# A change to a kernel

A Trainium2 kernel in raw Bass. Each change is traced through the code before it is run; then its result is given, and at the end why.

## The inputs

From the reference program:

~~~python
kernel_name = 'mk_gnn_preln_d2_gnn_r32_e559c8'
~~~

The reference program's inputs, by name, type and shape:

~~~text
x: float32 [512, 1024]
src: int32 [8192]
dst: int32 [8192]
edge_weight: float32 [8192]
L0_gnn_W_hh: float32 [2048, 1024]
L0_gnn_b_hh: float32 [1024]
L0_gnn_W_oo: float32 [2048, 1024]
L0_gnn_b_oo: float32 [1024]
L0_gnn_W_ho: float32 [2048, 1024]
L0_gnn_b_ho: float32 [1024]
L0_gnn_W_a: float32 [1024, 1]
L0_gnn_b_a: float32 [1]
L0_gnn_W_hn: float32 [2048, 1024]
L0_gnn_b_hn: float32 [1024]
L0_gnn_W_on: float32 [2048, 1024]
L0_gnn_b_on: float32 [1024]
L1_gnn_W: float32 [1024, 1024]
L1_gnn_b: float32 [1024]
~~~

## The kernel

This version passes the check below. Parts that the changes do not touch are left out, as marked.

~~~python
from contextlib import ExitStack
import concourse.bass as bass
from concourse import mybir
from concourse.alu_op_type import AluOpType as ALU
ACT = mybir.ActivationFunctionType
AX = mybir.AxisListType
F32, F32R, BF16, F16 = mybir.dt.float32, mybir.dt.float32r, mybir.dt.bfloat16, mybir.dt.float16
F8, U8, I32 = mybir.dt.float8e4, mybir.dt.uint8, mybir.dt.int32
P = 128
EPS = 1e-5
TINY = 1e-30
BIG = float(2 ** 20)
MARK = 64.0
# ... lines 14 to 19 stand in the diff
    runs.append((T - first, TILE_OO, first - TILE_OO))
    runs.append((T - TILE_OO, TILE_HH, TILE_OO - TILE_HH))
    runs.append((T - TILE_HH, 0, TILE_HH))
    return runs
class Step:
    def __init__(self, eng, sem):
        self.eng, self.sem, self.n = eng, sem, 0
    def __call__(self, ins):
        self.n += 1
        ins.then_inc(self.sem, 1)
        self.eng.wait_ge(self.sem, self.n)
def build(nc, x, src, dst, edge_w, W_hh, b_hh, W_oo, b_oo, W_ho, b_ho, W_a, b_a, W_hn, b_hn, W_on, b_on,
          W_1, b_1, out):
    N, D = x.shape
    E = src.shape[0]
    B, K, T = N // P, D // P, E // P
    H = D // 2
    CT = 8
    NC = T // CT
    CE = CT * P
    RUNS = tile_order(T)
    TE = T - TILE_HH
    kind_of = lambda i: 0 if i < T - TILE_OO else 1
    kinds = [(W_ho, b_ho), (W_oo, b_oo)]
    UNITS = 2 * len(kinds)
    C_TOP = K * UNITS
    C_HH = C_TOP + 2 * K
    C_BOT = C_HH + 2 * K
# ... lines 48 to 53 stand in the diff
        elif C_HH <= c < C_BOT:
            w, row = W_hh, (c - C_HH) * P
        elif c < C_L1:
            bottom = c >= C_BOT
            q, k = (c - (C_BOT if bottom else C_TOP)) // K, c % K
            w, row = (W_hn if bool(q) != bottom else W_on), bottom * D + k * P
        else:
            w, row = W_1, (c - C_L1) * P
        return w[row:row + P, :]
    with ExitStack() as ctx:
        place = [(nc.sbuf_base + 31) // 32 * 32]
        size = {F32: 4, F32R: 4, I32: 4, BF16: 2, F16: 2, U8: 1}
        def sb(name, shape, dt, over=None):
            n = size[dt]
            for d in shape[1:]:
                n *= d
            at = place[0] if over is None else over
            t = nc.alloc_sbuf_tensor_at(name, shape, dt, offset=at)
            if over is None:
                place[0] += (n + 31) // 32 * 32
                assert place[0] <= nc.sbuf_usable_end, (name, place[0])
            return t, at
        def sem(name):
            return ctx.enter_context(nc.semaphore(name))
        banks = ctx.enter_context(nc.psum_tensor("banks", [P, 8 * H], F32))
        bank = [banks[:, i * H:(i + 1) * H] for i in range(8)]
        xf, at = sb("xf", [P, B, D], F32)
        STAGE = 8
        stage, _ = sb("stage", [P, STAGE, H], F32, over=at)
        fT_hi, _ = sb("fT_hi", [P, K, N], F32R)
        fT_lo, _ = sb("fT_lo", [P, K, N], F32R)
        SLOTS = 4
        w_raw, at = sb("w_raw", [P, SLOTS, D], F32)
        out_stage, _ = sb("out_stage", [P, 8, H], F32, over=at)
        w_hi, at = sb("w_hi", [P, 4, D], F32R)
        w_lo, _ = sb("w_lo", [P, 4, D], F32R)
        RING = 4
        pair_size = 2 * (3 + 1) * N * 2
        pick_dst = [sb(f"pick_dst{r}", [P, 2, 3, N], BF16, over=at + r * pair_size)[0] for r in range(RING)]
        pick_src = [sb(f"pick_src{r}", [P, 2, N], BF16, over=at + r * pair_size + 2 * 3 * N * 2)[0]
                    for r in range(RING)]
        member, at = sb("member", [P, B, E], U8)
        hn_hi, _ = sb("hn_hi", [P, B, D], F32R, over=at)
# ... lines 97 to 108 stand in the diff
        masked, _ = sb("masked", [P, CE], U8)
        lift, at = sb("lift", [P, CE], F32)
        tally, _ = sb("tally", [P, E // 2], U8, over=at)
        ids_row, _ = sb("ids_row", [T, 2, P], I32, over=at)
        ids_rowf, _ = sb("ids_rowf", [T, 3, P], F32, over=at + 2 * P * 4)
        e_part, at_e = sb("e_part", [P, 3, T], F32)
        pair_row, _ = sb("pair_row", [1, 3, T // 2], F32, over=at_e)
        nibble, _ = sb("nibble", [1, T // 8, 4], F32, over=at_e + 3 * T // 2 * 4)
        ident, _ = sb("ident", [P, P], F32)
        node_no, _ = sb("node_no", [P, N], F16)
# ... lines 119 to 124 stand in the diff
        tile_lo, _ = sb("tile_lo", [T, 2], F32)
        pair_word, _ = sb("pair_word", [1, T // 8], I32)
        w_col, at = sb("w_col", [P, T, 4], BF16)
        part16, _ = sb("part16", [P, T], BF16)
        rest, _ = sb("rest", [P, T], F32, over=at)
        at_w = at
# ... lines 131 to 136 stand in the diff
        ba_rep, _ = sb("ba_rep", [P, 1], F32)
        ones_f, _ = sb("ones_f", [P, 1], F32)
        nhalf, _ = sb("nhalf", [P, B], F32)
        stats, _ = sb("stats", [P, B, 2, 6], F32)
        mv, _ = sb("mv", [P, B, 2], F32)
        veps, _ = sb("veps", [P, B], F32)
        rstd, _ = sb("rstd", [P, B], F32)
        count, _ = sb("count", [P, B, 2], F32)
        cmax, _ = sb("cmax", [P, B, NC], F32)
        deg_in, _ = sb("deg_in", [P, B], F32)
        deg_out, _ = sb("deg_out", [P, B], F32)
        wsum, _ = sb("wsum", [P, B], F32)
        w_out, _ = sb("w_out", [P, B], F32)
        f_dst, _ = sb("f_dst", [P, B], F32)
        f_src, _ = sb("f_src", [P, B], F32)
        rden, _ = sb("rden", [P, B], F32)
        mx, _ = sb("mx", [P, B], F32)
        mrest, _ = sb("mrest", [P, B], F32)
# ... lines 155 to 160 stand in the diff
        words_ready = sem("words_ready"); x_in = [sem(f"x_in{b}") for b in range(B)]
        ids_in = sem("ids_in"); wa_in = sem("wa_in")
        dst_in = [sem(f"dst_in{s}") for s in range(REPS)]
        bias_in = [sem(f"bias_in{s}") for s in range(2)]
        w_in = [sem(f"w_in{s}") for s in range(SLOTS)]
        stored = [sem(f"stored{s}") for s in range(STAGE)]
        row_in = [sem(f"row_in{s}") for s in range(ROWS)]
        hi_done = sem("hi_done"); lo_done = sem("lo_done"); chunk_used = sem("chunk_used")
        bank_done = sem("bank_done"); evac = sem("evac")
# ... lines 170 to 173 left out
        fT_hi_done = sem("fT_hi_done"); fT_lo_done = sem("fT_lo_done")
        member_done = sem("member_done"); count_done = sem("count_done"); edge_done = sem("edge_done")
# ... lines 176 to 181 left out
        hn_hi_done = sem("hn_hi_done"); hn_lo_done = sem("hn_lo_done")
        z_done = sem("z_done"); x_again = sem("x_again")
        x2_step = sem("x2_step"); t_ready = sem("t_ready"); out_ready = sem("out_ready")
# ... lines 185 to 193 stand in the diff
                else:
                    eng.wait_ge(bank_done, before + max(j, 1))
            elif unit == TOP:
                if j in (1, 7):
                    eng.wait_ge(chunk_used, first + (2 * K if j == 1 else K))
                else:
                    eng.wait_ge(bank_done, before + (j - 1 if j > 1 else 6))
            elif j == (3 if unit == HH else 7):
# ... lines 202 to 223 stand in the diff
        def send_lift(eng, c):
            eng.wait_ge(lift_ready, c + 1)
            for a in range(0, P, 32):
                eng.dma_start(lift_row[c, :, a:a + 32], liftT[a:a + CT, c % 2, :]).then_inc(lift_out, 16)
        def fetch_lift(eng, c):
            eng.wait_ge(lift_out, 16 * 4 * (c + 1))
            eng.wait_ge(count_done, 2 * B)
            if c >= 1:
                eng.wait_ge(max_done, B * c)
            eng.dma_start(lift[:, :], lift_row[c].rearrange("t p -> (t p)").partition_broadcast(P)).then_inc(lift_in, 16)
        block = ctx.enter_context(nc.Block())
        AB = ((0, 0), (0, 1), (1, 0))
        fT, wS, hn, adjT = (fT_hi, fT_lo), (w_hi, w_lo), (hn_hi, hn_lo), (adjT_hi, adjT_lo)
        @block.sync
        def _(sp):
            for b in range(B):
                sp.dma_start(xf[:, b, :], x[b * P:(b + 1) * P, :]).then_inc(x_in[b], 16)
            for a, arr in enumerate((src, dst, edge_w)):
                tgt = ids_row[:, a, :] if a < 2 else ids_rowf[:, a, :]
                for i0, t0, n in RUNS:
                    sp.dma_start(tgt[i0:i0 + n], arr[t0 * P:(t0 + n) * P].rearrange("(t p) -> t p", p=P)).then_inc(ids_in, 16)
# ... lines 245 to 251 stand in the diff
            for c in range(SLOTS):
                load(c)
            sp.dma_start(wa_rep[:, :], W_a.rearrange("d o -> (d o)").partition_broadcast(P)).then_inc(wa_in, 16)
            sp.dma_start(ba_rep[:, :], b_a.partition_broadcast(P)).then_inc(wa_in, 16)
            load_bias(0, b_ho)
# ... lines 257 to 273 stand in the diff
                load(c)
            sp.wait_ge(evac, 8 * UNITS + 8)
            load_bias(4, b_hh)
            for c in range(C_HH + LEAD, C_BOT + SLOTS):
                load(c)
            for c in range(SP_LIFT, NC):
                send_lift(sp, c)
                fetch_lift(sp, c)
            sp.wait_ge(me_done, 1)
            load_bias(5, b_1)
            sp.dma_start(hf[:, :, :], h_row.rearrange("(b p) d -> p b d", p=P)).then_inc(h_back, 16)
            sp.wait_ge(hn_lo_done, B)
            for c in range(C_BOT + SLOTS, C_BOT + K):
                load(c)
            for b in range(B):
                sp.dma_start(hf[:, b, :], x[b * P:(b + 1) * P, :]).then_inc(x_again, 16)
            for c in range(C_BOT + K, C_END):
                load(c)
            for j in range(8):
                m, n = j // 2, j % 2
                sp.wait_ge(out_ready, j + 1)
                sp.dma_start(out[m * P:(m + 1) * P, n * H:(n + 1) * H], out_stage[:, j, :]).then_inc(out_stored, 16)
            sp.wait_ge(out_stored, 16 * 8)
        @block.gpsimd
        def _(pool):
            pool.memset(ident[:, :], 0.0).then_inc(consts2, 1)
            pool.iota(node_no[:, :], [[1, N]], base=0, channel_multiplier=0,
                      allow_small_or_imprecise_dtypes=True).then_inc(consts, 1)
            pool.iota(node_id[:, :], [[P, B]], base=0, channel_multiplier=1,
# ... lines 303 to 307 left out
            pool.affine_select(out=ident[:, :], in_=ident[:, :], compare_op=ALU.not_equal, fill=1.0, base=0,
                               pattern=[[-1, P]], channel_multiplier=1).then_inc(consts, 1)
            pool.wait_ge(consts, 6)
            def power(n, dst_t, src_t, ready, done):
                pool.wait_ge(ready, n)
# ... lines 313 to 341 stand in the diff
                pool.wait_ge(adj_done, T // 2 + pair - (RING - 1))
                t = 2 * pair
                pool.tensor_scalar(pick_src[pair % RING][:, 0, :], node_no[:, :], ids_f[:, 0, t:t + 1], None,
# ... lines 345 to 348 left out
        def _(act):
            def dst_rep_load(c):
                i0 = c * CT
                for p0, t0, n in RUNS:
                    a, z = max(i0, p0), min(i0 + CT, p0 + n)
                    if a < z:
                        t = t0 + a - p0
                        act.dma_start(dst_rep[:, c % REPS, (a - i0) * P:(z - i0) * P],
                                      dst[t * P:(t + z - a) * P].partition_broadcast(P)).then_inc(dst_in[c % REPS], 16)
            def hi(c):
                act.wait_ge(w_in[c % SLOTS], 16 * (c // SLOTS + 1))
                if c >= 4:
                    act.wait_ge(chunk_used, c - 3)
                act.activation(w_hi[:, c % 4, :], w_raw[:, c % SLOTS, :], ACT.Copy).then_inc(hi_done, 1)
# ... lines 363 to 367 left out
            for f in range(K):
                act.wait_ge(hT_ready, f + 1)
                act.activation(fT_hi[:, f, :], bank[f][:, :], ACT.Copy).then_inc(fT_hi_done, 1)
            hi(2)
# ... lines 372 to 385 stand in the diff
                if half or b:
                    act.wait_ge(count_done, half * B + b)
                act.activation(tally[:, :], member[:, b, half * (E // 2):(half + 1) * (E // 2)], ACT.Copy,
                               accum_out=count[:, b, half:half + 1]).then_inc(count_done, 1)
            def high_of_edges(side):
                for g in range(K // 2):
                    act.wait_ge(hhT_ready, side * (K // 2) + g + 1)
                    act.activation(fT_hi[:, 2 * g:2 * g + 2, side * 2 * P:(side + 1) * 2 * P],
                                   bank[4 + g].rearrange("p (f e) -> p f e", f=2), ACT.Copy).then_inc(hh_hi_done, 1)
            sends = {after: c for c, after in enumerate(SEND_AFTER)}
            fetches = {after: c for c, after in enumerate(FETCH_AFTER)}
            for c in range(4, C_BOT):
                if c == C_HH + 4:
                    act.wait_ge(chunk_used, C_HH)
                    high_of_edges(0)
# ... lines 401 to 412 stand in the diff
                    count_nodes(1, c - 20)
                if c in sends:
                    send_lift(act, sends[c])
# ... lines 416 to 418 left out
            def pick(pair, tiles, first_pair):
                slot = pair % RING
                if first_pair + pair >= RING:
                    act.wait_ge(adj_done, first_pair + pair - (RING - 1))
                for r in tiles:
                    t = pair * 2 + r
                    act.activation(pick_src[slot][:, r, :].bitcast(F16), node_no[:, :], ACT.Abs, bias=ids_f[:, 0, t:t + 1],
# ... lines 426 to 428 left out
                part = pick_src[slot][:, tiles[0]:2, :]
                act.activation(part, part.bitcast(F16), ACT.Relu, bias=ones_f[:, 0:1], scale=-1.0).then_inc(odd_ready, 1)
            for pair in range(T // 2):
                if pair == 0:
                    act.wait_ge(hh_logits, TILE_HH)
# ... lines 434 to 439 left out
            for s in range(B):
                act.wait_ge(adjT_done, s + 1)
                act.activation(adjwT[:, s, :], bank[4 + s][:, :], ACT.Copy).then_inc(adjwT_ready, 1)
            for pair in range(EARLY, T // 2):
                pick(pair, (1,), T // 2)
                if pair % CT == CT - 1:
                    act.wait_ge(h_back, 16)
                    b = pair // CT
                    act.activation(hn_hi[:, b, :], hf[:, b, :], ACT.Copy).then_inc(hn_hi_done, 1)
            for s in range(B):
                act.wait_ge(adjT_done, B + s + 1)
                act.activation(adjT_hi[:, s, :], bank[4 + s][:, :], ACT.Copy).then_inc(adjT_hi_done, 1)
            for c in range(C_BOT, C_BOT + 4):
                hi(c)
            for f in range(K):
                act.wait_ge(z_done, f + 1)
                act.activation(fT_hi[:, f, :], bank[f][:, :], ACT.Copy).then_inc(fT_hi_done, 1)
            act.wait_ge(adjwT_ready, B)
            for s in range(B):
                act.activation(adjT_hi[:, s, :], adjwT[:, s, :], ACT.Copy).then_inc(adjT_hi_done, 1)
# ... lines 460 to 466 left out
            for f in range(K):
                act.wait_ge(z_done, K + f + 1)
                act.activation(fT_hi[:, f, :], bank[f][:, :], ACT.Copy).then_inc(fT_hi_done, 1)
# ... lines 470 to 472 left out
        def _(dve):
            step = Step(dve, own)
            def build_member(c, b):
                if b == 0:
                    dve.wait_ge(dst_in[c % REPS], 16 * dst_loads(c))
                ins = dve.tensor_scalar(member[:, b, c * CE:(c + 1) * CE], dst_rep[:, c % REPS, :],
                                        node_id[:, b:b + 1], MARK, ALU.is_equal, ALU.mult)
                if b == B - 1:
                    ins.then_inc(member_done, 1)
# ... lines 482 to 496 left out
            def lo(c):
                dve.wait_ge(hi_done, c + 1)
                if c >= 4:
                    dve.wait_ge(chunk_used, c - 3)
                dve.tensor_tensor(w_lo[:, c % 4, :], w_raw[:, c % SLOTS, :], w_hi[:, c % 4, :].bitcast(F32), ALU.subtract
                                  ).then_inc(lo_done, 1)
            norm_stats(range(B), x_in)
            dve.tensor_scalar(veps[:, :], mv[:, :, 1], EPS, None, ALU.add).then_inc(var_ready, 1)
            lo(0)
            dve.wait_ge(rstd_ready, 1)
            for b in range(B):
                dve.tensor_scalar(xf[:, b, :], xf[:, b, :], mv[:, b, 0:1], rstd[:, b:b + 1], ALU.subtract,
                                  ALU.mult).then_inc(h_pre, 1)
            dve.wait_ge(ids_in, 16 * 3 * len(RUNS))
            step(dve.tensor_copy(ids_rowf[:, 0:2, :], ids_row[:, 0:2, :]))
            dve.wait_ge(consts, 6)
            block_no = ids_row[:, 0, :].bitcast(F32)
            step(dve.tensor_scalar(block_no, ids_rowf[:, 1, :], float(P), None, ALU.is_ge))
            for b in range(2, B):
                step(dve.scalar_tensor_tensor(block_no, ids_rowf[:, 1, :], float(b * P), block_no, ALU.is_ge, ALU.add))
            dve.tensor_reduce(tile_lo[:, 0:1], block_no, AX.X, ALU.min)
# ... lines 518 to 523 stand in the diff
                    "o (p r) -> o p r", r=2), AX.X, op))
            for k in range(4):
                ins = dve.memset(nibble[:, :, k:k + 1], float(16 ** k))
            step(ins)
            step(dve.scalar_tensor_tensor(pair_row[:, 2, :], pair_row[:, 1, :], 4.0, pair_row[:, 0, :], ALU.mult, ALU.add))
            step(dve.tensor_tensor(nibble[:, :, :], nibble[:, :, :], pair_row[:, 2, :].rearrange("o (w k) -> o w k", k=4),
                                   ALU.mult))
            step(dve.tensor_reduce(pair_row[:, 0, 0:T // 8], nibble[:, :, :], AX.X, ALU.add))
            dve.tensor_copy(pair_word[:, :], pair_row[:, 0, 0:T // 8]).then_inc(words_ready, 1)
            def split3(parts, whole, n):
                src_ap = whole
                for k in range(3):
                    step(dve.tensor_copy(part16[:, :], src_ap))
                    step(dve.tensor_copy(parts[:, k, :], part16[:, :]))
                    if k < 2:
                        step(dve.tensor_tensor(rest[:, :], src_ap, parts[:, k, :], ALU.subtract))
                        src_ap = rest[:, :]
            for f in range(K):
# ... lines 542 to 559 stand in the diff
                dve.transpose(liftT[:, c % 2, :], lifted[:, c % 2, :]).then_inc(lift_ready, 1)
            def chunk_max(c):
                dve.wait_ge(lift_in, 16 * (c + 1))
                for b in range(B):
                    if c or b:
# ... lines 565 to 577 stand in the diff
            for c in range(1, 4):
                lo(c)
            split3(w_part, ids_f[:, 2, :], T)
            dve.memset(w_col[:, :, 0:1], 1.0)
            step(dve.tensor_copy(w_col[:, :, 1:4], w_part.rearrange("p k t -> p t k")))
            step(dve.memset(lifted[:, :, :], 0.0))
            dve.wait_ge(words_ready, 1)
            dve.wait_ge(wa_in, 32)
            def keep_top(banks):
                for j in banks:
                    m, n = j // 2, j % 2
                    bank_ready(dve, TOP, j)
                    dve.tensor_tensor(xf[:, m, n * H:(n + 1) * H], bank[j][:, :],
                                      bias[:, 0 if m < BLOCK_H else 1, n * H:(n + 1) * H], ALU.add).then_inc(evac, 1)
            def low_of_edges(side):
                for g in range(K // 2):
                    dve.wait_ge(hh_hi_done, side * (K // 2) + g + 1)
                    part = (slice(None), slice(2 * g, 2 * g + 2), slice(side * 2 * P, (side + 1) * 2 * P))
                    dve.tensor_tensor(fT_lo[part], bank[4 + g].rearrange("p (f e) -> p f e", f=2),
                                      fT_hi[part].bitcast(F32), ALU.subtract).then_inc(hh_lo_done, 1)
            lifts = {after: c for c, after in enumerate(LIFT_AFTER)}
            maxes = {after: c for c, after in enumerate(MAX_AFTER)}
# ... lines 600 to 613 stand in the diff
                    step(dve.tensor_reduce(deg_in[:, :], count[:, :, :], AX.X, ALU.add))
                if c == C_TOP + 11:
# ... lines 616 to 622 stand in the diff
                    low_of_edges(0)
                if c == C_HH + 7:
                    low_of_edges(1)
                if c in lifts:
# ... lines 627 to 629 left out
            dve.wait_ge(bias_in[0], 48)
            for r in range(TILE_HH):
                for n in range(2):
                    bank_ready(dve, HH, 2 * r + n)
                    ins = dve.tensor_tensor(h_edge[:, 0, r, n * H:(n + 1) * H], bank[2 * r + n][:, :],
                                            bias[:, 0, n * H:(n + 1) * H], ALU.add)
                step(ins)
                dve.scalar_tensor_tensor(h_edge[:, 0, r, :], h_edge[:, 0, r, :], 0.0, wa_rep[:, :], ALU.max, ALU.mult,
                                         accum_out=logit[:, TE + r:TE + r + 1]).then_inc(hh_logits, 1)
            def spread(word, pair, parts, first_pair):
                k, slot = pair % 4, pair % RING
# ... lines 641 to 643 left out
                with dve.Fori(lo_b, hi_b + 1) as b:
                    for r in range(2):
                        t = pair * 2 + r
                        dve.scalar_tensor_tensor(pick_dst[slot][:, r, :, bass.ds(b * P, P)],
                                                 node_no[:, None, bass.ds(b * P, P)].broadcast_to([P, 3, P]),
                                                 ids_f[:, 1, t:t + 1], parts[:, :, t:t + 1].broadcast_to([P, 3, P]),
                                                 ALU.is_equal, ALU.mult)
                dve.memset(pair_end[:, first_pair + pair:first_pair + pair + 1], 0.0).then_inc(pair_ready, 1)
# ... lines 652 to 658 stand in the diff
                    spread(words[pair // 4], pair, w_part, 0)
                if t == TE - 2:
                    chunk_max(6)
            chunk_max(7)
            dve.wait_ge(max_done, B * NC)
            step(dve.tensor_reduce(mx[:, :], cmax[:, :, :], AX.X, ALU.max))
            left = mx
            for k in range(3):
# ... lines 667 to 669 left out
                else:
                    step(ins)
# ... lines 672 to 685 left out
            dve.tensor_tensor(w_out[:, :], mrest[:, :], deg_out[:, :], ALU.mult).then_inc(wdeg_ready, 1)
            dve.wait_ge(fac_ready, 1)
            for b in range(B):
                dve.tensor_scalar(adj[:, b, :], bank[b][:, :], f_dst[:, b:b + 1], None, ALU.mult).then_inc(adj_ready, 1)
# ... lines 690 to 692 left out
            dve.tensor_tensor(me[:, :], rest[:, :], lb[:, :], ALU.subtract).then_inc(arg_ready, 1)
# ... lines 694 to 708 left out
            for b in range(B):
                dve.tensor_scalar(adj[:, b, :], bank[b][:, :], rden[:, b:b + 1], None, ALU.mult).then_inc(adj_ready, 1)
            def low_of(dst_t, s, psum, hi_t, hi_sem, hi_n, done):
                dve.wait_ge(hi_sem, hi_n)
                dve.tensor_tensor(dst_t[:, s, :], psum, hi_t[:, s, :].bitcast(F32), ALU.subtract).then_inc(done, 1)
# ... lines 714 to 725 left out
            def second_x(m):
                for n in range(2):
# ... lines 728 to 730 left out
                    dve.scalar_tensor_tensor(xf[:, m, a:z], xf[:, m, a:z], 0.0, hf[:, m, a:z], ALU.max,
                                             ALU.add).then_inc(x2_step, 1)
                dve.wait_ge(x2_step, 2 * m + 2)
                norm_stats((m,))
            def root(m):
                dve.tensor_scalar(veps[:, :], mv[:, :, 1], EPS, None, ALU.add).then_inc(var_ready, 1)
            def second_h(m):
                dve.wait_ge(rstd_ready, 2 + m)
                step(dve.tensor_tensor(rstd[:, m:m + 1], rstd[:, m:m + 1], f_src[:, m:m + 1], ALU.mult))
                dve.tensor_scalar(hf[:, m, :], xf[:, m, :], mv[:, m, 0:1], rstd[:, m:m + 1], ALU.subtract,
                                  ALU.mult).then_inc(h_pre, 1)
# ... lines 742 to 762 left out
            dve.wait_ge(bias_in[1], 48)
            for j in range(8):
# ... lines 765 to 768 left out
                dve.scalar_tensor_tensor(out_stage[:, j, :], out_stage[:, j, :], 0.0, xf[:, m, a:z], ALU.max,
                                         ALU.add).then_inc(out_ready, 1)
        @block.tensor
        def _(pe):
# ... lines 773 to 784 left out
                        ins.then_inc(hT_ready, 1)
            pe.wait_ge(words_ready, 1)
            pe.wait_ge(ids_ready, 1)
# ... lines 788 to 798 stand in the diff
                    for p, (a, b) in enumerate(AB):
                        ins = pe.matmul(bank[j][:, :], fT[a][:, k, m * P:(m + 1) * P],
                                        wS[b][:, slot, n * H:(n + 1) * H],
                                        start=(k == 0 and p == 0), stop=(k == K - 1 and p == 2))
                    if k == K - 1 and j != banks[-1]:
# ... lines 804 to 812 stand in the diff
                chunk(C_TOP + k, k, k % 4, range(2, 8), 8 * UNITS - 8)
            for k in range(K):
                chunk(C_TOP + K + k, k, k % 4, range(2), 8 * UNITS - 8)
            def transpose_edges(side):
                for r in range(TILE_HH):
                    pe.wait_ge(hh_in[side][r], 16)
                for g in range(K // 2):
                    if side == 0:
                        pe.wait_ge(evac, 8 * UNITS + g + 3)
                    else:
                        pe.wait_ge(hh_lo_done, g + 1)
                    for i in range(2):
                        for r in range(TILE_HH):
# ... lines 826 to 830 left out
            pe.wait_ge(evac, 8 * UNITS + 8)
            for k in range(2 * K):
                if k == K - 2:
                    transpose_edges(1)
                side = k // K
                pe.wait_ge(hh_lo_done, side * (K // 2) + (k % K) // 2 + 1)
                pe.wait_ge(lo_done, C_HH + k + 1)
                for j in range(2 * TILE_HH):
# ... lines 839 to 843 left out
                    if k == 2 * K - 1 and j < 2 * TILE_HH - 1:
                        ins.then_inc(bank_done, 1)
                ins.then_inc(chunk_used, 1)
# ... lines 847 to 858 left out
            def adj_sum(first_pair, deg):
                for pair in range(T // 2):
                    k, slot = pair % 4, pair % RING
# ... lines 862 to 887 left out
            pe.wait_ge(hh_logits, TILE_HH)
# ... lines 889 to 920 left out
            def products(c0, blocks):
                banks = range(2 * blocks[0], 2 * blocks[-1] + 2)
                for k in range(K // 2):
                    chunk(c0 + k, k, k % 4, banks, None)
                for m in blocks:
                    for k in range(K // 2, K):
                        if m == blocks[0]:
                            pe.wait_ge(lo_done, c0 + k + 1)
                        for n in range(2):
# ... lines 930 to 933 left out
                            if k == K - 1 and 2 * m + n != banks[-1]:
                                ins.then_inc(bank_done, 1)
                        if m == blocks[-1]:
                            ins.then_inc(chunk_used, 1)
            features(range(B), 0, 0, True)
            pe.wait_ge(fT_lo_done, 2 * K)
# ... lines 940 to 944 left out
            pe.wait_ge(fT_lo_done, 3 * K)
# ... lines 946 to 964 left out
~~~

## The check

Each version is built for the chip and then run in the instruction-level simulator with its race detector on. The run must end, and the outputs must be finite and agree with the reference within bounds. A version can fail by a data race, a semaphore race, a deadlock, NaN or inf, wrong values, a read of memory that it has not written, or a refusal by the build. The simulator fills memory that was never written with NaN and refuses most reads of bytes that still belong to an earlier tile.

## Change 1, to the kernel above

~~~diff
--- before.py
+++ after.py
@@ -14,6 +14,7 @@
 MARK_F8 = 2.0
 TILE_HH, TILE_OO = 2, 12
 BLOCK_H = 1
+EARLY_TILES = 16
 def tile_order(T):
     first = 16
     runs = [(0, first, T - first)]
@@ -48,6 +49,10 @@
     C_L1 = C_BOT + 2 * K
     C_END = C_L1 + K
     def chunk_rows(c):
+        if c < 2 * K:
+            q, half, side = c % 4, c // K, (c // 4) % 2
+            row = side * D + 2 * q * P
+            return W_ho[row:row + 2 * P, half * H:(half + 1) * H].rearrange("(k p) d -> p k d", k=2)
         if c < C_TOP:
             u, k = c // K, c % K
             w, row = kinds[u // 2][0], (u % 2) * D + k * P
@@ -97,12 +102,12 @@
         hn_lo, _ = sb("hn_lo", [P, B, D], F32R, over=at + B * D * 4)
         hf, _ = sb("hf", [P, B, D], F32, over=at + 2 * B * D * 4)
         adjwT, _ = sb("adjwT", [P, B, N], F32, over=at + 3 * B * D * 4)
-        ROWS, REPS = 5, 6
+        ROWS, REPS = 5, 4
         rows, at = sb("rows", [P, ROWS, 2, D], F32)
-        dst_rep, _ = sb("dst_rep", [P, REPS, CE], I32, over=at)
         adjT_hi, _ = sb("adjT_hi", [P, B, N], F32R, over=at + ROWS * 2 * D * 4 - 2 * B * N * 4)
         adjT_lo, _ = sb("adjT_lo", [P, B, N], F32R, over=at + ROWS * 2 * D * 4 - B * N * 4)
         h_edge, at = sb("h_edge", [P, 2, TILE_HH, D], F32)
+        dst_rep, _ = sb("dst_rep", [P, REPS, CE], I32, over=at)
         adj, _ = sb("adj", [P, B, N], F32, over=at)
         wa_rep, _ = sb("wa_rep", [P, D], F32)
         bias, at = sb("bias", [P, 2, D], F32)
@@ -119,6 +124,7 @@
         zeros, _ = sb("zeros", [P, P], BF16)
         ids_f, _ = sb("ids_f", [P, 3, T], F32)
         ids_i, _ = sb("ids_i", [P, 2, T], I32)
+        ids_right, _ = sb("ids_right", [P, 2, EARLY_TILES], I32)
         node_id, _ = sb("node_id", [P, B], F32)
         w_part, _ = sb("w_part", [P, 3, T], F32, over=at_e)
         pair_end, _ = sb("pair_end", [P, T], BF16)
@@ -131,6 +137,7 @@
         logit, at = sb("logit", [P, T], F32)
         ex, _ = sb("ex", [P, T], F32, over=at)
         lb, _ = sb("lb", [P, T], F32)
+        logit2, _ = sb("logit2", [P, EARLY_TILES], F32)
         lifted, _ = sb("lifted", [P, 2, 32], F32)
         liftT, _ = sb("liftT", [P, 2, 32], F32)
         me, _ = sb("me", [P, T], F32, over=at_w + T * 4)
@@ -155,6 +162,7 @@
         mpart, _ = sb("mpart", [P, B, 3], BF16)
         table = [[nc.dram_tensor(f"table{k}{s}", [N, D], F32, kind="Internal").ap() for s in range(2)]
                  for k in range(3)]
+        table_left = [nc.dram_tensor(f"table_left{s}", [N, H], F32, kind="Internal").ap() for s in range(2)]
         h_row = nc.dram_tensor("h_row", [N, D], F32, kind="Internal").ap()
         lift_row = nc.dram_tensor("lift_row", [NC, CT, P], F32, kind="Internal").ap()
         h_out = sem("h_out"); hh_in = [[sem(f"hh_in{side}{r}") for r in range(TILE_HH)] for side in range(2)]; hhT_ready = sem("hhT_ready"); hh_hi_done = sem("hh_hi_done"); hh_lo_done = sem("hh_lo_done"); hh_logits = sem("hh_logits"); h_back = sem("h_back")
@@ -185,9 +193,16 @@
         out_stored = sem("out_stored")
         TOP, HH, BOT, L1 = UNITS, UNITS + 1, UNITS + 2, UNITS + 3
         first_chunk = {TOP: C_TOP, HH: C_HH, BOT: C_BOT, L1: C_L1}
-        done_before = {TOP: 7 * UNITS, HH: 7 * UNITS + 6, BOT: 7 * UNITS + 9, L1: 7 * UNITS + 15}
+        in_halves = 4 * 3
+        in_units = in_halves + 7 * (UNITS - 2)
+        done_before = {TOP: in_units, HH: in_units + 6, BOT: in_units + 9, L1: in_units + 15}
+        def half_ready(eng, part, m):
+            if m == B - 1:
+                eng.wait_ge(chunk_used, 4 * (part + 1))
+            else:
+                eng.wait_ge(bank_done, 3 * part + m + 1)
         def bank_ready(eng, unit, j):
-            first, before = first_chunk.get(unit, K * unit), done_before.get(unit, 7 * unit)
+            first, before = first_chunk.get(unit, K * unit), done_before.get(unit, in_halves + 7 * (unit - 2))
             if unit == BOT:
                 if j in (1, 7):
                     eng.wait_ge(chunk_used, first + (K if j == 1 else 2 * K))
@@ -202,22 +217,28 @@
                 eng.wait_ge(chunk_used, first + (2 * K if unit == HH else K))
             else:
                 eng.wait_ge(bank_done, before + j + 1)
-        MIX = 48
-        EDGES_BY = [0] * C_BOT
-        for c in range(20, C_BOT):
-            if c < 28:
-                n = 2 * (c - 19)
-            elif c < 36:
-                n = 16 + min(2 * (c - 27), 13 + (c - 34))
+        MIX, WHOLE = 48, 2
+        JOBS = [(i, 0) for i in range(EARLY_TILES)]
+        for i in range(EARLY_TILES):
+            JOBS += [(i, 1), (EARLY_TILES + i, WHOLE)]
+        JOBS += [(i, WHOLE) for i in range(2 * EARLY_TILES, TE)]
+        JOBS_MIX = MIX + EARLY_TILES
+        last_job = {i: n for n, (i, part) in enumerate(JOBS)}
+        JOBS_BY = [0] * C_BOT
+        for c in range(13, C_BOT):
+            if c < 22:
+                n = min(2 * (c - 12), EARLY_TILES)
+            elif c < 38:
+                n = EARLY_TILES + 2 * (c - 21)
             elif c < C_HH:
-                n = 30 + min(c - 35, 10)
+                n = 48 + (c - 37)
             else:
-                n = min(40 + (c - C_HH + 1) // 2, MIX)
-            EDGES_BY[c] = n
-        LIFT_AFTER = (24, 28, 33, 38, 46, C_HH + 15)
-        SEND_AFTER = (26, 30, 34, 40, 47, C_HH + 15)
-        FETCH_AFTER = (27, 31, 36, 42, C_HH, C_HH + 15)
-        MAX_AFTER = (29, 34, 38, 45, C_HH + 8)
+                n = min(58 + (c - C_HH + 1) // 2, JOBS_MIX)
+            JOBS_BY[c] = n
+        LIFT_AFTER = (30, 38, 40, 42, 50, C_HH + 15)
+        SEND_AFTER = (32, 40, 42, 44, 51, C_HH + 15)
+        FETCH_AFTER = (33, 41, 44, 47, C_HH + 5, C_HH + 15)
+        MAX_AFTER = (35, 43, 46, C_HH + 1, C_HH + 10)
         def pairs_after(i):
             return range(2 * i, 2 * i + 2) if i < TE - MIX - 1 else range(2 * i, T // 2)
         SP_LIFT = 6
@@ -245,7 +266,10 @@
             def load(c):
                 if c >= SLOTS:
                     sp.wait_ge(lo_done, c - SLOTS + 1)
-                sp.dma_start(w_raw[:, c % SLOTS, :], chunk_rows(c)).then_inc(w_in[c % SLOTS], 16)
+                to = w_raw[:, c % SLOTS, :]
+                if c < 2 * K:
+                    to = to.rearrange("p (k d) -> p k d", k=2)
+                sp.dma_start(to, chunk_rows(c)).then_inc(w_in[c % SLOTS], 16)
             def load_bias(n, vec):
                 sp.dma_start(bias[:, n % 2, :], vec.partition_broadcast(P)).then_inc(bias_in[n % 2], 16)
             LEAD = 7
@@ -257,17 +281,30 @@
             load_bias(1, b_oo)
             sp.wait_ge(h_ready, B)
             sp.dma_start(h_row.rearrange("(b p) d -> p b d", p=P), xf[:, :, :]).then_inc(h_out, 16)
-            for c in range(SLOTS, K + LEAD):
+            for c in range(SLOTS, 4 + LEAD):
                 load(c)
-            for u in range(UNITS):
+            for part in range(4):
+                for m in range(B):
+                    e = B * part + m
+                    sp.wait_ge(evac, e + 1)
+                    half = part // 2
+                    sp.dma_start(table[0][part % 2][m * P:(m + 1) * P, half * H:(half + 1) * H],
+                                 stage[:, e % STAGE, :]).then_inc(stored[e % STAGE], 16)
+                    if half == 0:
+                        sp.dma_start(table_left[part][m * P:(m + 1) * P, :],
+                                     stage[:, e % STAGE, :]).then_inc(stored[e % STAGE], 16)
+                for c in range(4 * (part + 1) + LEAD, 4 * (part + 2) + LEAD if part < 3 else 3 * K + LEAD):
+                    load(c)
+            load_bias(2, b_hn)
+            for u in range(2, UNITS):
                 for j in range(8):
                     e = 8 * u + j
                     sp.wait_ge(evac, e + 1)
                     m, n = j // 2, j % 2
                     sp.dma_start(table[u // 2][u % 2][m * P:(m + 1) * P, n * H:(n + 1) * H],
                                  stage[:, e % STAGE, :]).then_inc(stored[e % STAGE], 16)
-                if u % 2 == 1:
-                    load_bias(2 + u // 2, (b_hn, b_on)[u // 2])
+                if u == UNITS - 1:
+                    load_bias(3, b_on)
                 for c in range(K * (u + 1) + LEAD, K * (u + 2) + LEAD):
                     load(c)
             for c in range(C_TOP + LEAD + K, C_HH + LEAD):
@@ -313,29 +350,41 @@
                 pool.tensor_tensor(dst_t[:, :], src_t[:, :], nhalf[:, :], ALU.pow).then_inc(done, 1)
             power(1, rstd, veps, var_ready, rstd_ready)
             pool.wait_ge(ids_ready, 1)
-            def fetch(i):
-                kind, slot = kind_of(i), i % ROWS
-                if i >= ROWS:
-                    pool.wait_ge(edge_done, i - ROWS + 1)
+            def fetch(n):
+                i, part = JOBS[n]
+                kind, slot = kind_of(i), n % ROWS
+                cols = slice(0, D) if part == WHOLE else slice(part * H, (part + 1) * H)
+                if n >= ROWS:
+                    pool.wait_ge(edge_done, n - ROWS + 1)
                 for side in range(2):
-                    pool.indirect_dma_start(out=rows[:, slot, side, :], out_offset=None, in_=table[kind][side],
-                                            in_offset=bass.IndirectOffsetOnAxis(ap=ids_i[:, side, i:i + 1], axis=0)
+                    rows_of, ids = table[kind][side], ids_i[:, side, i:i + 1]
+                    if part == 0:
+                        rows_of = table_left[side]
+                    elif part == 1:
+                        rows_of, ids = rows_of.rearrange("n (h d) -> (n h) d", h=2), ids_right[:, side, i:i + 1]
+                    pool.indirect_dma_start(out=rows[:, slot, side, cols], out_offset=None, in_=rows_of,
+                                            in_offset=bass.IndirectOffsetOnAxis(ap=ids, axis=0)
                                             ).then_inc(row_in[slot], 16)
-            def tables_stored(kind):
+            def tables_stored(times):
                 for s in range(STAGE):
-                    pool.wait_ge(stored[s], 16 * 2 * (kind + 1))
-            pool.wait_ge(h_out, 16)
-            for side in range(2):
-                for r in range(TILE_HH):
-                    i = TE + r
-                    pool.indirect_dma_start(out=h_edge[:, side, r, :], out_offset=None, in_=h_row,
-                                            in_offset=bass.IndirectOffsetOnAxis(ap=ids_i[:, side, i:i + 1], axis=0)
-                                            ).then_inc(hh_in[side][r], 16)
-            tables_stored(0)
-            for i in range(TE):
-                if i and kind_of(i) != kind_of(i - 1):
-                    tables_stored(kind_of(i))
-                fetch(i)
+                    pool.wait_ge(stored[s], 16 * (times + 1))
+            def fetch_h_edges():
+                pool.wait_ge(h_out, 16)
+                pool.wait_ge(member_done, NC)
+                for side in range(2):
+                    for r in range(TILE_HH):
+                        i = TE + r
+                        pool.indirect_dma_start(out=h_edge[:, side, r, :], out_offset=None, in_=h_row,
+                                                in_offset=bass.IndirectOffsetOnAxis(ap=ids_i[:, side, i:i + 1], axis=0)
+                                                ).then_inc(hh_in[side][r], 16)
+            for n, (i, part) in enumerate(JOBS):
+                times = 2 * (kind_of(i) + 1) if part else 1
+                if n == 0 or times != stored_times:
+                    tables_stored(times)
+                    stored_times = times
+                if n == 3 * EARLY_TILES:
+                    fetch_h_edges()
+                fetch(n)
             power(1, f_dst, wsum, wsum_ready, fac_ready)
             power(1, f_src, w_out, wdeg_ready, fac_ready)
             for pair in range(T // 2):
@@ -372,14 +421,22 @@
             for c in range(REPS):
                 dst_rep_load(c)
             hi(3)
+            def evacuate_half(part):
+                if part == 0:
+                    act.wait_ge(h_out, 16)
+                else:
+                    act.wait_ge(evac, B * part)
+                for m in range(B):
+                    e = B * part + m
+                    half_ready(act, part, m)
+                    if e >= STAGE:
+                        act.wait_ge(stored[e % STAGE], 16 * (e // STAGE + 1))
+                    act.activation(stage[:, e % STAGE, :], bank[m][:, :], ACT.Copy).then_inc(evac, 1)
             def evacuate(u):
-                if u == 0:
-                    act.wait_ge(h_out, 16)
                 for j in range(8):
                     e = 8 * u + j
                     bank_ready(act, u, j)
-                    if e >= STAGE:
-                        act.wait_ge(stored[e % STAGE], 16 * (e // STAGE))
+                    act.wait_ge(stored[e % STAGE], 16 * (e // STAGE + 1))
                     act.activation(stage[:, e % STAGE, :], bank[j][:, :], ACT.Copy).then_inc(evac, 1)
             def count_nodes(half, b):
                 act.wait_ge(member_done, (half + 1) * NC // 2)
@@ -401,12 +458,13 @@
                 if c == C_HH + 8:
                     high_of_edges(1)
                 hi(c)
-                if c == 11:
-                    for r in range(REPS, NC):
-                        act.wait_ge(member_done, r - REPS + 1)
-                        dst_rep_load(r)
-                if c in (11, 27):
-                    evacuate((c - 11) // K)
+                if 5 <= c < 5 + NC - REPS:
+                    act.wait_ge(member_done, c - 4)
+                    dst_rep_load(c - 1)
+                if c in (7, 15):
+                    evacuate_half(c // 4 - 1)
+                if c == 27:
+                    evacuate(2)
                 if c in (15, 16, 17, 18):
                     count_nodes(0, c - 15)
                 if c in (20, 21, 22, 23):
@@ -518,6 +576,7 @@
             dve.tensor_reduce(tile_lo[:, 1:2], block_no, AX.X, ALU.max).then_inc(idsf_ready, 1)
             dve.wait_ge(idsT_ready, 1)
             step(dve.tensor_copy(ids_f[:, :, :], bank[K - 1][:, 0:3 * T].rearrange("p (a t) -> p a t", a=3)))
+            dve.tensor_scalar(ids_right[:, :, :], ids_f[:, 0:2, 0:EARLY_TILES], 2.0, 1.0, ALU.mult, ALU.add)
             dve.tensor_copy(ids_i[:, :, :], ids_f[:, 0:2, :]).then_inc(ids_ready, 1)
             for k, op in enumerate((ALU.min, ALU.max)):
                 step(dve.tensor_reduce(pair_row[:, k, :], bank[K - 1][0:1, (3 + k) * T:(4 + k) * T].rearrange(
@@ -542,18 +601,24 @@
                 dve.wait_ge(fT_hi_done, f + 1)
                 dve.tensor_tensor(fT_lo[:, f, :], bank[f][:, :], fT_hi[:, f, :].bitcast(F32), ALU.subtract
                                   ).then_inc(fT_lo_done, 1)
-            def edge(i):
-                r = i % ROWS
-                dve.wait_ge(row_in[r], (i // ROWS + 1) * 32)
-                step(dve.tensor_tensor(rows[:, r, 0, :], rows[:, r, 0, :], rows[:, r, 1, :], ALU.add))
-                dve.scalar_tensor_tensor(rows[:, r, 0, :], rows[:, r, 0, :], 0.0, wa_rep[:, :], ALU.max, ALU.mult,
-                                         accum_out=logit[:, i:i + 1]).then_inc(edge_done, 1)
+            def edge(n):
+                i, part = JOBS[n]
+                r = n % ROWS
+                cols = slice(0, D) if part == WHOLE else slice(part * H, (part + 1) * H)
+                to = logit2[:, i:i + 1] if part == 1 else logit[:, i:i + 1]
+                dve.wait_ge(row_in[r], (n // ROWS + 1) * 32)
+                step(dve.tensor_tensor(rows[:, r, 0, cols], rows[:, r, 0, cols], rows[:, r, 1, cols], ALU.add))
+                dve.scalar_tensor_tensor(rows[:, r, 0, cols], rows[:, r, 0, cols], 0.0, wa_rep[:, cols], ALU.max, ALU.mult,
+                                         accum_out=to).then_inc(edge_done, 1)
             def lift_chunk(c):
                 a, z = c * CT, (c + 1) * CT
-                dve.wait_ge(edge_done, min(z, TE))
+                dve.wait_ge(edge_done, max(last_job[i] for i in range(a, min(z, TE))) + 1)
                 if c == NC - 1:
                     dve.wait_ge(hh_logits, TILE_HH)
-                step(dve.tensor_scalar(lb[:, a:z], logit[:, a:z], ba_rep[:, 0:1], None, ALU.add))
+                if a < EARLY_TILES:
+                    step(dve.scalar_tensor_tensor(lb[:, a:z], logit[:, a:z], ba_rep[:, 0:1], logit2[:, a:z], ALU.add, ALU.add))
+                else:
+                    step(dve.tensor_scalar(lb[:, a:z], logit[:, a:z], ba_rep[:, 0:1], None, ALU.add))
                 step(dve.tensor_scalar(lifted[:, c % 2, 0:CT], lb[:, a:z], BIG, None, ALU.add))
                 if c >= 2:
                     dve.wait_ge(lift_out, 16 * 4 * (c - 1))
@@ -565,13 +630,25 @@
                         dve.wait_ge(max_done, B * c + b)
                     dve.tensor_tensor_reduce(masked[:, :], lift[:, :], member[:, b, c * CE:(c + 1) * CE], 1.0 / MARK, 0.0,
                                              ALU.mult, ALU.max, cmax[:, b, c:c + 1]).then_inc(max_done, 1)
+            def evacuate_half(part):
+                dve.wait_ge(bias_in[0], 16)
+                dve.wait_ge(h_out, 16)
+                dve.wait_ge(evac, B * part)
+                n = part // 2
+                for m in range(B):
+                    e = B * part + m
+                    half_ready(dve, part, m)
+                    if e >= STAGE:
+                        dve.wait_ge(stored[e % STAGE], 16 * (e // STAGE + 1))
+                    dve.tensor_tensor(stage[:, e % STAGE, :], bank[B + m][:, :], bias[:, 0, n * H:(n + 1) * H],
+                                      ALU.add).then_inc(evac, 1)
             def evacuate(u):
                 kind = u // 2
                 dve.wait_ge(bias_in[kind % 2], 16 * (kind // 2 + 1))
                 for j in range(8):
                     e = 8 * u + j
                     bank_ready(dve, u, j)
-                    dve.wait_ge(stored[e % STAGE], 16 * (e // STAGE))
+                    dve.wait_ge(stored[e % STAGE], 16 * (e // STAGE + 1))
                     n = j % 2
                     dve.tensor_tensor(stage[:, e % STAGE, :], bank[j][:, :], bias[:, kind % 2, n * H:(n + 1) * H],
                                       ALU.add).then_inc(evac, 1)
@@ -600,14 +677,14 @@
             done = 0
             for c in range(4, C_BOT):
                 lo(c)
-                if c < 20:
-                    for part in (2 * (c - 4), 2 * (c - 4) + 1):
-                        build_member(part // B, part % B)
-                for i in range(done, EDGES_BY[c]):
-                    edge(i)
-                done = max(done, EDGES_BY[c])
-                if c == 19:
-                    evacuate(1)
+                if c < 4 + NC:
+                    for b in range(B):
+                        build_member(c - 4, b)
+                if c in (11, 19):
+                    evacuate_half(c // 4 - 1)
+                for n in range(done, JOBS_BY[c]):
+                    edge(n)
+                done = max(done, JOBS_BY[c])
                 if c == 35:
                     evacuate(3)
                     dve.wait_ge(count_done, 2 * B)
@@ -616,7 +693,7 @@
                     dve.wait_ge(bias_in[1], 32)
                     dve.wait_ge(bias_in[0], 32)
                     for s in range(STAGE):
-                        dve.wait_ge(stored[s], 16 * UNITS)
+                        dve.wait_ge(stored[s], 16 * (UNITS + 1))
                     keep_top(range(2, 8))
                 if c == C_HH + 3:
                     keep_top(range(2))
@@ -652,7 +729,7 @@
             words = [dve.value_load(pair_word[0:1, q:q + 1], min_val=0, max_val=16 ** 4 - 1) for q in range(T // 8)]
             chunk_max(5)
             for t in range(MIX, TE):
-                edge(t)
+                edge(EARLY_TILES + t)
                 if t % CT == CT - 1 or t == TE - 1:
                     lift_chunk(t // CT)
                 for pair in pairs_after(t - MIX):
@@ -788,11 +865,9 @@
             for b in range(B):
                 ins = pe.transpose(bank[K - 1][:, b * P:(b + 1) * P], xf[:, b, (K - 1) * P:K * P], ident[:, :])
             ins.then_inc(hT_ready, 1)
-            def chunk(c, k, slot, banks, evac_wait, first=False):
+            def chunk(c, k, slot, banks, evac_wait):
                 pe.wait_ge(lo_done, c + 1)
                 for j in banks:
-                    if first and k == 0:
-                        pe.wait_ge(fT_lo_done, j + 1)
                     if k == 0 and evac_wait is not None:
                         pe.wait_ge(evac, evac_wait + (j + 1))
                     m, n = j // 2, j % 2
@@ -804,9 +879,27 @@
                         ins.then_inc(bank_done, 1)
                 ins.then_inc(chunk_used, 1)
             ALL = range(8)
-            for k in range(K):
-                chunk(k, k, k % 4, ALL, None, first=True)
-            with pe.Fori(1, UNITS) as u:
+            def half_chunk(part, q):
+                c, base = 4 * part + q, B * (part % 2)
+                pe.wait_ge(lo_done, c + 1)
+                for i in range(2):
+                    k = 2 * q + i
+                    if part == 0:
+                        pe.wait_ge(fT_lo_done, max(B, k + 1))
+                    for m in range(B):
+                        if part >= 2 and k == 0:
+                            pe.wait_ge(evac, B * (part - 2) + m + 1)
+                        for p, (a, b) in enumerate(AB):
+                            ins = pe.matmul(bank[base + m][:, :], fT[a][:, k, m * P:(m + 1) * P],
+                                            wS[b][:, c % 4, i * H:(i + 1) * H],
+                                            start=(k == 0 and p == 0), stop=(k == K - 1 and p == 2))
+                        if k == K - 1 and m < B - 1:
+                            ins.then_inc(bank_done, 1)
+                ins.then_inc(chunk_used, 1)
+            for part in range(4):
+                for q in range(4):
+                    half_chunk(part, q)
+            for u in range(2, UNITS):
                 for k in range(K):
                     chunk(u * K + k, k, k % 4, ALL, u * 8 - 8)
             for k in range(K):
~~~

### Trace

1. Hunks in order.
   - EARLY_TILES=16.
   - Chunks 0..15 become two 128-row blocks by half of the columns.
   - REPS goes 6 to 4, and `dst_rep` moves from `rows` onto `h_edge`.
   - New `ids_right`, `logit2` and `table_left`.
   - `done_before`, `half_ready`, the JOBS list and the lift schedules.
   - SP loads and stores go by part.
   - Pool `fetch` goes by job, and `fetch_h_edges` moves later.
   - ACT and DVE get `evacuate_half`, and the stored thresholds rise by 16.
   - `edge` and `lift_chunk` use jobs and `logit2`.
   - PE gets `half_chunk`, and its Fori is unrolled.

2. Sizes: the code's use of 8 banks and halves fits N=512, D=1024, H=512, K=8, B=4, T=64. Then UNITS=4, C_TOP=32, C_HH=48, C_BOT=64, TE=62, NC=8.

3. Weights. For c=5: part 1, q=1, half 0, side 1, rows 1024+256..1024+511, placed as [p, 2, 512]. `half_chunk` uses k=2q+i, so k=2,3, against `wS[b][:, c % 4, i * H:(i + 1) * H]`. Block i holds rows (2q+i)·128 of that side, which matches. For c=15: half 1, side 1, q=3, k=6,7. The last part writes table[0][1], right half. The layout is right.

4. PSUM. Does part 0 overwrite transposed features still being read? Banks 0..3 wait for `fT_lo_done` at `max(B, k + 1)`, so at least 4; by k=7 it is 8, which frees banks 4..7 for part 1. Part 2 bank m waits evac m+1, part 3 waits 4+m+1. Unit 2 bank j waits 9+j, which is the evacuation of e=8+j. Each output is one 2 KiB bank, with `start` on its first matmul alone. Closed.

5. Counts: bank_done gets 3 per part, 12 in all, then 7 for each of units 2 and 3: 26, which is `in_units`. `half_ready` for part 2, m=0 asks 7; for m=3 chunk_used 12. Unit 2, j=7 asks chunk_used 24. These agree.

6. evac is raised by two engines. Can the order mix? Part 1 (DVE) waits evac 4, part 2 (ACT) 8, part 3 (DVE) 12. Unit 2 finishes a bank only after all its k=0 chunks, which wait evac up to 16. Unit 3 waits up to 24. Every threshold therefore has one source.

7. `stored`: parts 0 and 1 store each slot twice, giving 32; parts 2 and 3 add 16, giving 48; units 2 and 3 give 64 and 80. Reuse at e=8 waits 32, at e=16 waits 48, at e=24 waits 64. `tables_stored` waits 32 for times=1, 48 for 2, 80 for 4; `keep_top` waits 80. Nothing waits at 16, where two DMAs in flight could blend their increments; the Trainium skill's DMA page warns that intermediate values do not say which bytes landed. Only full totals are used.

8. Is `stage`, which lies over `xf`, written before h has left? Both `evacuate_half` functions are behind `h_out` 16 (ACT at part 0, DVE each time; ACT part 2 comes later in order). The transposes end before the matmuls that raise bank_done.

9. `dst_rep` is 4·1024·4=16384 bytes, exactly `h_edge` (2·2·1024·4). Could an h_edge gather land on live ids? `fetch_h_edges` waits `member_done, NC`, which follows the last read. Reload: ACT at c=5 waits member_done 1 and loads chunk 4 in slot 0; at c=8 waits 4 and loads chunk 7 in slot 3. DVE builds chunk 4 at c=8 and chunk 7 at c=11, so nothing circles. `dst_loads` is left out; its use of REPS cannot be seen.

10. Gathers. Part 0 reads `table_left[side]` by id; part 1 reads (n h) rows with 2·id+1, at most 1023 of 1024. `ids_right` is written by DVE just before `ids_i`, whose `ids_ready` Pool awaits. Is the first write covered by the second's increment? The Trainium skill gives VectorE a strict FIFO queue and says a DRAIN holds the next start until the pipe empties, warning that this is no same-engine read-after-write fence. Here the consumer is Pool and waits for the completion of the later instruction. That carries the earlier write.

11. Jobs: 16+32+30=78. Tile i≥32 is job i+16, so `edge(EARLY_TILES + t)` at t=48 is job 64=JOBS_MIX. Slot n%5, two gathers of 16 each: job 7 waits 64 on slot 2. Reuse waits edge_done n-4. Half jobs read only the `cols` gathered, so unfilled halves stay unread.

12. Lifts. Chunk 0 needs job 30, so edge_done 31; JOBS_BY[30]=34. Chunk 1 needs 47; by c=38 there are 49. Chunk 4 needs 56; at c=50, 59. Chunk 5 needs 64; at c=63, 64. `logit2` is added for a=0 and 8 only, the 16 split tiles; ReLU and product split by column, so the sum is unchanged.

13. Deadlock through SP. Loads run 4..10, then 11..14 after part 0, 15..18 after part 1, 19..22 after part 2, 23..30 after part 3, 31..38, 39..46, then 47 on: no gap.
   - Part 1 is evacuated at DVE c=11, needing lo(11), loaded after part 0.
   - Edges start at c=13, when 12..14 are already loaded and the part 1 stores need nothing more from DVE.
   - ACT c=15 (part 2) needs load 15, issued after part 1.
   - DVE c=19 (part 3) needs load 19, issued after part 2; jobs before it are all part 0.
   - Job 16 comes at c=22, after part 3; lo(22) is loaded after part 2.
   - ACT c=27 and DVE c=35 need loads 27 and 35, issued in the groups ending at 30 and 38.

14. Lift traffic: ACT sends at 32 and fetches at 33, DVE maxes at 35. Fetch 1 at 41 needs max_done 4 (DVE 35); fetch 2 at 44 needs 8 (DVE 43); fetch 3 at 47 needs 12 (DVE 46); fetch 4 at 53 needs 16 (DVE 49); fetch 5 at 63 needs 20 (DVE 58). Lift 3 at 42 waits send 1 at 40; lift 5 at 63 waits send 4 at 51. No cycle appears.

15. Pool at job 48 needs edge_done 44 or fewer, reached at c=35, then h_out and member_done; none depends on the later `hh_in` consumers. Bias slot 0 is reloaded after SP saw evac 16, past the last b_ho read; slot 1 after evac 32.

16. Space and operands: 128+64 bytes are added and none removed, small growth. The scalar_tensor_tensor operands all lie in SBUF and start at partition 0.

17. No fault follows from the printed lines. The riskiest new access is the h_edge gather over `dst_rep`, closed by `pool.wait_ge(member_done, NC)`; next is the doubled `stored` count, closed by `16 * (e // STAGE + 1)`. What remains is the unseen `dst_loads`. The forecast is a pass.

Verdict before the run: it passes the check (chance of passing: 84 in 100).

### Result

The version failed with a semaphore race.

~~~text
SemaphoreRace: Activation (I-1382) waits for semaphore $162 lift_out >= 192, which can be met by Activation (I-1365) (incremented it to 144), Activation (I-1366) (incremented it to 160), Activation (I-1367) (incremented it to 176), Activation (I-1368) (incremented it to 192) and also by Activation (I-1376) (incremented it to 208), Activation (I-1377) (incremented it to 224), Activation (I-1378) (incremented it to 240), Activation (I-1379) (incremented it to 256): on hardware the wait may pass after either.
~~~

## Trying a fix

I-1382 is the wait in `fetch_lift(eng, 2)`: `16 * 4 * (c + 1)` is 192. The four DMAs of send 2 (I-1365 to I-1368) raise `lift_out` from 128 to 192. I-1376 to I-1379 are send 3, which raises it to 256. The change gives send 3 and fetch 2 the same step 44, and the wait follows the send on Activation. Send 3 is therefore ordered neither after that wait nor after the completion of send 2, so 192 may be reached while send 2 is unfinished. Each fetch c must precede send c+1. Every other pair of `SEND_AFTER` and `FETCH_AFTER` keeps that order. Moving send 3 to 45 supplies it and leaves fetch 2 behind the maximum at 43.

~~~diff
--- before.py
+++ after.py
@@ -237,5 +237,5 @@
             JOBS_BY[c] = n
         LIFT_AFTER = (30, 38, 40, 42, 50, C_HH + 15)
-        SEND_AFTER = (32, 40, 42, 44, 51, C_HH + 15)
+        SEND_AFTER = (32, 40, 42, 45, 51, C_HH + 15)
         FETCH_AFTER = (33, 41, 44, 47, C_HH + 5, C_HH + 15)
         MAX_AFTER = (35, 43, 46, C_HH + 1, C_HH + 10)
~~~

Fetch 2 at 44 now waits for 192 before send 3 is issued at 45, so the increments to 256 are ordered after that wait. The fetches at 33, 41, 47 and 53 precede the sends at 40, 42, 51 and 63. Fetch 3 at 47 still follows send 3, and lift 5 waits for 256 only at 63, so no deadlock appears. No count or space changes. The remaining risk is a second fault hidden behind this one, likely in lines left out. Chance of passing: 87 in 100.

The patched version passed the check.

The pass confirms that the collision of send 3 and fetch 2 was the fault and that no second one lay behind it in this check; the patched version was not run on a chip. The patch cures the fault. It gives up only the issue of send 3 at trip 44, one trip earlier, and leaves the rest of the change standing. "Each fetch c must precede send c+1" in the try is stricter than the rule: an order of send c+1 after the completion of send c would also do. Issuing the send after the fetch is how this patch supplies the order.

## Why change 1 failed

The deciding rule is that an increment which a wait did not count is safe if it is ordered after the wait, or after the increments that the wait counted. Before the change, `SEND_AFTER` put send 3 at 40, behind fetch 2 at 36.

A chip would be exposed too. The Trainium skill's DMA page states that two DMAs in flight on one semaphore can let a wait pass early, and that HWDGE posts the unused engines' increments at once. The fetch could then read stale `lift_row[2]`; this was not run.

The trace in hindsight. Step 14 went wrong. It listed "fetch 2 at 44 needs 8 (DVE 43)" and ended "No cycle appears", so it tested the lift traffic only for deadlock. It never set send 3 beside that fetch and did not trace the `lift_out` thresholds of the fetches. Its "lift 5 at 63 waits send 4 at 51" is also false: `16 * 4 * (c - 1)` is 256 for chunk 5, which sends 0 to 3 complete.

Step 7 had the deciding rule in hand, that increments of DMAs in flight can blend, but used it for `stored` alone. No step asked what keeps the increments of two sends on `lift_out` apart.

Laying `SEND_AFTER` and `FETCH_AFTER` side by side shows the shared trip 44. The shared `C_HH + 15` entries for chunk 5 show that a send goes before a fetch within a trip, since that fetch waits for its own send.

Step 17 therefore ranked the wrong risks, and its forecast of a pass does not follow. The job counts of steps 11 and 12 hold when recounted.

To carry over. When a change retimes sends and fetches that share one cumulative DMA semaphore, merge the tables into one issue order per engine, and check that each later send is ordered after every wait on an earlier total, or after the completion of the sends which that wait counts.
